# A change to a kernel

A Trainium2 kernel in raw Bass. Each change is traced through the code before it is run; then its result is given, and at the end why.

## The inputs

From the reference program:

~~~python
kernel_name = 'mk_cond_resid_d4_seqx_r4_e9d981'
~~~

The reference program's inputs, by name, type and shape:

~~~text
x: float32 [8, 256, 512]
cond_2048: float32 [8, 512]
L0_cond_b: float32 [512]
L1_cond_coupling: float32 [512, 512]
L1_cond_bias: float32 [512]
L2_cond_Wq: float32 [16, 256, 16]
L2_cond_Wk: float32 [16, 256, 16]
L2_cond_Wv: float32 [16, 256, 16]
L2_cond_Wo: float32 [256, 256]
L3_cond_W_emb: float32 [512, 1024]
L3_cond_b_emb: float32 [1024]
L3_cond_g_norm: float32 [512]
L3_cond_W_qkv: float32 [512, 1536]
L3_cond_g_q: float32 [32]
L3_cond_g_k: float32 [32]
L3_cond_W_out: float32 [512, 512]
~~~

## The kernel

This version passes the check below. Parts that the changes do not touch are left out, as marked.

~~~python
from contextlib import ExitStack
import concourse.bass as bass
from concourse import mybir
F32 = mybir.dt.float32
F16 = mybir.dt.float16
I32 = mybir.dt.int32
ALU = mybir.AluOpType
ACT = mybir.ActivationFunctionType
AX = mybir.AxisListType
RMAX = bass.bass_isa.ReduceOp.max
P = 128
DT = 0.01
H = DT / 2
EPSILON, ALPHA, BETA, CLAMP = 0.08, 0.7, 0.8, 20.0
SHIFT = ALPHA / BETA
RMS_EPS = 1e-6
BIG = 3.0e38
class Signal:
    def __init__(self, sem, per, base=0):
        self.sem, self.per, self.base, self.n = sem, per, base, 0
    def by(self, ins):
        self.n += 1
        ins.then_inc(self.sem, 1)
        return self.n
    def wait(self, eng, turn, n):
        eng.wait_ge(self.sem, turn * self.per + (self.base + n))
def build(nc, x, cond, L0_b, coupling, L1_bias, Wq, Wk, Wv, Wo, W_emb, b_emb, g_norm, W_qkv, g_q, g_k,
          W_out, out):
    B, T, D = x.shape
    TAPS = cond.shape[0]
    C = D // P
    TC = T // P
    CB = C * B
    HEADS, DK = Wq.shape[0], Wq.shape[2]
    DH = g_q.shape[0]
    NH = D // DH
    HPC = P // DH
# ... lines 38 to 40 left out
    with ExitStack() as ctx:
        def sb(name, shape, dt=F32):
            return ctx.enter_context(nc.sbuf_tensor(name, shape, dt))
        def sem(name):
            return ctx.enter_context(nc.semaphore(name))
# ... lines 46 to 48 left out
        c_hi = sb("c_hi", [P, C, D], F16)
        c_lo = sb("c_lo", [P, C, D], F16)
# ... lines 51 to 68 left out
        ebits = sb("ebits", [P, 2], I32)
        pow2 = sb("pow2", [P, 2])
        cs = sb("consts", [P, 10])
        bounds = sb("bounds", [P, 4])
        gains = sb("gains", [P, HPC + 1])
        of_head = sb("of_head", [P, HPC])
        Z = [sb(f"stage{k}_qp", [P, 2 * CB]) for k in range(4)]
        tanh_hl = sb("tanh_hl", [P, C, 2 * B], F16)
        tanh_f = sb("tanh_f", [P, CB])
        qsq = sb("qsq", [P, CB])
        yv = sb("q_minus_beta_p", [P, CB])
        wv_ = sb("linear_part", [P, CB])
        cub = sb("cubic_part", [P, CB])
        q_hd = sb("q_plus_drive", [P, CB])
        q_hd2 = sb("half_q_plus_drive", [P, CB])
        acc_hd = sb("acc_q_drive", [P, CB])
        acc = sb("acc_qp", [P, 2 * CB])
        acc_d = sb("acc_plus_drive", [P, CB])
        beta_p = sb("minus_beta_p", [P, CB])
        q3 = sb("q3_sum", [P, CB])
        qv = sb("q_unclipped", [P, CB])
        p3 = sb("p3_sum", [P, CB])
        q4h = sb("stage3_half_q", [P, CB])
        prod = sb("prod", [P, TAPS * CB])
        half = sb("half_sum", [P, 4 * CB])
# ... lines 94 to 139 left out
        rden3 = sb("rden3", [P, TC, NH])
        xl = [e2[:, j] for j in range(4)]
        bank = [ctx.enter_context(nc.psum_tensor(f"bank{i}", [P, 512], F32)) for i in range(5)]
        psC = ctx.enter_context(nc.psum_tensor("psC", [P, 4, 256], F32))
        bank += [psC[:, 0:2, :].rearrange("p a b -> p (a b)"), psC[:, 2:4, :].rearrange("p a b -> p (a b)")]
        bank.append(ctx.enter_context(nc.psum_tensor("bank7", [P, 512], F32)))
        psS = psC[:, 0:3, 0:CB]
        s_ld = sem("weights_loaded")
        s_lc = sem("coupling_loaded")
        s_lr = sem("rows_loaded")
# ... lines 150 to 160 left out
        s_const = sem("consts_ready")
        s_chi = sem("c_hi_ready")
        s_emb = sem("emb_products")
        s_prm = sem("params_ready")
# ... lines 165 to 168 left out
        s_xe = [sem(f"x_evacuated{j}") for j in range(2)]
        s_pad = sem("pad_cleared")
        s_drv = sem("drive_ready")
        s_q = [sem(f"stage{k}_q_ready") for k in range(4)]
        s_hi = [sem(f"stage{k}_tanh_hi") for k in range(4)]
        s_tf = [sem(f"stage{k}_tanh_f") for k in range(4)]
        s_sq = [sem(f"stage{k}_q_squared") for k in range(4)]
        s_lo = [sem(f"stage{k}_tanh_lo") for k in range(4)]
        s_mm = [sem(f"stage{k}_coupling") for k in range(4)]
        s_pv = sem("p_bounded_above")
        s_qv = sem("q_bounded_above")
        s_clip = sem("q_clipped")
        s_p0 = sem("stage0_p")
        s_p = [None] + [sem(f"stage{k}_p") for k in range(1, 4)]
        s_y = [sem(f"stage{k}_y") for k in range(4)]
        s_acc = sem("stage2_acc")
        s_accd = sem("acc_for_stage3")
        s_hd = [sem("stage0_q_plus_drive"), None, None, sem("stage3_acc_plus_drive")]
        s_w = [sem(f"stage{k}_linear") for k in range(4)]
        s_b = [sem(f"stage{k}_addend") for k in range(4)]
        s_tr = sem("trace_done")
        s_vm = sem("v_bound_parts_ready")
        s_vs = sem("v_scale_ready")
        s_vma = sem("v_bound_parts_all")
        block = ctx.enter_context(nc.Block())
        def r8(a):
            return a.rearrange("p (c b) -> p c b", b=B)
        def signal(name, per):
            return Signal(sem(name), per, 1)
        def tail_signals():
            return dict(
# ... lines 200 to 218 left out
        S = tail_signals()
        MAX_ROW, KEY_SCORES, WEIGHTED, HEAD_TURNED, L2_OUT = 0, (2, 4), 6, 8, 10
        @block.sync
        def _(sp):
            for signal_ in (s_xt, *s_xe, *(one_.sem for one_ in S.values())):
                sp.sem_inc(signal_, 1)
            sp.dma_start(coup, coupling.rearrange("(c p) m -> p c m", p=P)).then_inc(s_lc, 16)
            one = lambda a: a.rearrange("(o d) -> o d", o=1)
            sp.dma_start(rows[0:B, :], cond).then_inc(s_lr, 16)
# ... lines 228 to 230 left out
            for r, v in ((13, g_q), (14, g_k)):
                sp.dma_start(rows[r:r + 1, :].rearrange("o (h d) -> o h d", d=DH),
                             one(v).unsqueeze(1).to_broadcast([1, NH, DH])).then_inc(s_lr, 16)
            with sp.Fori(0, B // 2) as i:
                for j in range(4):
# ... lines 236 to 246 left out
            def masks(f):
                S["st"].wait(sp, f, 0)
                row = cond[bass.ds(f, 1), :]
                sp.dma_start(hmask[:], row.to_broadcast([DK, D])).then_inc(S["hm"].sem, 16)
                sp.dma_start(k2t[32:33, :], row).then_inc(S["hm"].sem, 16)
            def store(b):
                for tc in range(TC):
                    S["res"].wait(sp, b, tc + 1)
                    sp.dma_start(out[bass.ds(b, 1), tc * P:(tc + 1) * P, :].rearrange("o t d -> (o t) d"),
                                 res[:, tc]).then_inc(S["stored"].sem, 16)
# ... lines 257 to 309 left out
            def batch_params(f):
                S["xnt"].wait(pool, f, 0)
                S["h2"].wait(pool, f, 0)
                S["par"].by(g.tensor_copy(par[:], params[:, bass.ds(f, 1), :].rearrange("p o c -> p (o c)")))
            def x3_rms(f):
                S["ms"].wait(pool, f, 1)
                S["r3"].by(g.tensor_tensor(r3[:], ms3[:], halves[:, 0:TC], ALU.pow))
            def back(b):
                S["x3"].wait(pool, b, 2)
                S["rs"].wait(pool, b, 0)
                S["keep"].by(g.tensor_tensor(x3k, x3, ones[:].unsqueeze(2).to_broadcast([P, TC, D]), ALU.mult))
                for i in range(4):
                    S["hm3"].wait(pool, b, i + 1)
                    S["hr"].by(g.tensor_tensor(hr[:, i], hms[:, i], halves[:], ALU.pow))
# ... lines 324 to 331 left out
        def _(act):
            a = nc.scalar
            with act.Fori(0, B // 2) as i:
                for j in (1, 3):
# ... lines 336 to 339 left out
                    a.copy(dst[:, bass.ds(bb, 1)].rearrange("p o c t -> p (o c) t"),
                           bank[j][:].rearrange("p (c t) -> p c t", c=C)).then_inc(s_xe[1], 1)
            a.preload_act_table(ACT.Tanh)
            act.wait_ge(s_const, 1)
            scale = []
            for j in range(3):
                reg = act.alloc_register(f"tanh_scale{j}")
                act.reg_load(reg, cs[0:1, j:j + 1].bitcast(I32))
                scale.append(reg)
            with act.Fori(0, T) as t:
                step = act.snap(t + 1)
                for k in range(4):
                    src, s = ((q3[:], scale[2]), (Z[1][:, 0:CB], scale[0]), (Z[2][:, 0:CB], scale[0]),
                              (q4h[:], scale[1]))[k]
                    act.wait_ge(s_q[k], step)
                    a.activation(tanh_hl[:, :, 0:B], r8(src), ACT.Tanh, scale=s).then_inc(s_hi[k], 1)
                    a.activation(tanh_f[:], src, ACT.Tanh, scale=s).then_inc(s_tf[k], 1)
                    if k == 0:
                        act.wait_ge(s_clip, step)
                        a.activation(qsq[:], Z[0][:, 0:CB], ACT.Square, scale=scale[0]).then_inc(s_sq[0], 1)
                        a.activation(trace[:, bass.ds(t * CB, CB)], Z[0][:, 0:CB], ACT.Copy)
                    else:
                        a.activation(qsq[:], src, ACT.Square, scale=s).then_inc(s_sq[k], 1)
            act.wait_ge(s_clip, T + 1)
            a.activation(trace[:, T * CB:(T + 1) * CB], Z[0][:, 0:CB], ACT.Copy).then_inc(s_tr, 1)
            a.preload_act_table(ACT.Exp)
            act.wait_ge(s_vs, 1)
            def x2_first(f):
                S["xtr"].wait(act, f, 1)
                S["x3"].wait(act, f, 0)
                S["x2"].by(a.copy(x2[:, 0], bank[6][:]))
            def queries_values(f):
                S["proj"].wait(act, f, 1)
                S["st"].wait(act, f, 0)
                S["qkv2"].by(a.activation(q2t[0:DK, :], bank[6][0:DK, :], ACT.Copy, scale=SCALE2))
                S["proj"].wait(act, f, 2)
                S["pv"].wait(act, f, 0)
                S["qkv2"].by(a.copy(v2[:, :, 0:DK], bank[7][:, 0:C * DK].rearrange("p (c k) -> p c k", c=C)))
            def max_row(f):
                S["mt"].wait(act, f, 1)
                S["mrow"].by(a.copy(q2t[64:65, :], bank[6][0:1, :]))
            def key_exps(f, n):
                for kc in (2 * n, 2 * n + 1):
                    S["st"].wait(act, f, kc + 1)
                    S["e2"].by(a.activation(e2[:, kc], bank[6 + kc % 2][:], ACT.Exp))
            def head_turned(f):
                S["h2t"].wait(act, f, 1)
                S["h2e"].by(a.copy(head2t[:], bank[7][0:DK, :]))
            def x3_squares(f):
                S["xnp"].wait(act, f, 0)
                for tc in range(TC):
                    S["x3"].wait(act, f, tc + 1)
                    S["ss"].by(a.activation(x3n[:, tc], x3[:, tc], ACT.Square, accum_out=ss3[:, tc:tc + 1]))
            def normed_turned(f, b):
                S["par"].wait(act, f, 1)
                if b is not None:
                    S["qkv"].wait(act, b, 6)
                for dc in range(C):
                    if dc % 2 == 0:
                        S["xnp"].wait(act, f, dc // 2 + 1)
                    S["xnt"].by(a.activation(xnt[:, dc], bank[6 + dc // 2][:, (dc % 2) * T:(dc % 2 + 1) * T],
                                             ACT.Identity, bias=par[:, 8 + dc:9 + dc], scale=par[:, 4 + dc:5 + dc]))
            def back(b, f):
                def squares(i):
                    S["qkv"].wait(act, b, i // 2 * 3 + i % 2 + 1)
                    if i >= 2:
                        S["hs"].wait(act, b, i - 1)
                    S["sqr"].by(a.activation(sqs[i % 2][:], bank[i // 2 * 3 + i % 2][:], ACT.Square))
                def values(tc):
                    S["qkv"].wait(act, b, tc * 3 + 3)
                    S["pv3"].wait(act, b, 0)
                    S["v3"].by(a.activation(v3h[:, tc], bank[tc * 3 + 2][:], ACT.Copy, scale=vscale[:, 0:1]))
# ... lines 412 to 428 left out
                def exps(h):
                    S["m3"].wait(act, b, h + 1)
                    if h >= 2:
                        S["et"].wait(act, b, h - 1)
                    for tc in range(TC):
                        e = a.activation(e3[h % 2][:, tc], bank[h % 2][:, tc * T:(tc + 1) * T], ACT.Exp,
                                         bias=negmax3[:, h % 2, tc:tc + 1],
                                         accum_out=den3[:, tc, h:h + 1])
                    S["e3"].by(e)
# ... lines 438 to 473 left out
        def _(pe):
# ... lines 475 to 496 left out
            for n in range(2 * C):
                for c in range(C):
                    ins = mm(bank[4][:, 64 + n * B:64 + (n + 1) * B], wemb[:, c, n * P:(n + 1) * P], cols[:, c, 0:B],
                             start=(c == 0), stop=(c == C - 1))
            ins.then_inc(s_emb, 1)
            pe.wait_ge(s_fold, 1)
            for c in range(2):
                ins = mm(bank[7][0:DK, 0:T], fold[:], wo2[:, c], start=(c == 0), stop=(c == 1))
            ins.then_inc(s_wos, 1)
            pe.wait_ge(s_chi, 2)
            with pe.Fori(0, T) as t:
                step = pe.snap(t + 1)
                for k in range(4):
                    pe.wait_ge(s_hi[k], step)
                    for kc in range(C):
                        for m in range(C):
                            mm(psC[:, 0, m * B:(m + 1) * B], c_lo[:, kc, m * P:(m + 1) * P], tanh_hl[:, kc, 0:B],
                               start=(kc == 0 and m == 0), stop=False, skip_group_check=True)
                    pe.wait_ge(s_lo[k], step)
                    for m in range(C):
                        for kc in range(C):
                            ins = mm(psC[:, 0:2, m * B:(m + 1) * B], c_hi[:, kc, m * P:(m + 1) * P],
                                     tanh_hl[:, kc, :].rearrange("p (s b) -> p s b", s=2),
                                     start=False, stop=(kc == C - 1 and m == C - 1), skip_group_check=True)
                    ins.then_inc(s_mm[k], 1)
            pe.wait_ge(s_q[0], T + 1)
            def x2_turns(f):
                S["xnt"].wait(pe, f, 0)
                S["x2t"].wait(pe, f, 5)
                for tc in range(TC):
                    for c in range(C):
                        ins = tr(bank[6 + tc][:, c * P:(c + 1) * P], x2t[:, c, tc * P:(tc + 1) * P], ident[:])
                    S["xtr"].by(ins)
            def projections(f):
                S["x2"].wait(pe, f, 2)
                for tc in range(TC):
                    ins = mm(bank[6][:], wqk2[:, tc], x2[:, tc], start=(tc == 0), stop=(tc == TC - 1))
                S["proj"].by(ins)
                for c in range(C):
                    for tc in range(TC):
                        ins = mm(bank[7][:, c * DK:(c + 1) * DK], x2[:, tc, c * P:(c + 1) * P], wv2[:, tc],
                                 start=(tc == 0), stop=(tc == TC - 1))
                S["proj"].by(ins)
            def query_scores(f, n):
                if n == 0:
                    S["qkv2"].wait(pe, f, 2)
                    S["kk"].wait(pe, f, 1)
                    S["hm_done"].wait(pe, f, 2)
                for qc in (2 * n, 2 * n + 1):
                    if qc >= 2:
                        S["mx"].wait(pe, f, qc - 1)
                    S["sc"].by(mm(bank[6 + qc % 2][:], q2t[0:64, qc * P:(qc + 1) * P], k2t[0:64, :], start=True,
                                  stop=True))
            def max_row(f):
                S["mx"].wait(pe, f, 4)
                for qc in range(C):
                    ins = tr(bank[6][0:1, qc * P:(qc + 1) * P], negmax2[:, qc:qc + 1], ident[:])
                S["mt"].by(ins)
            def key_scores(f, n):
                if n == 0:
                    S["mrow"].wait(pe, f, 1)
                for kc in (2 * n, 2 * n + 1):
                    if kc >= 2:
                        S["e2"].wait(pe, f, kc - 1)
                    S["st"].by(mm(bank[6 + kc % 2][:], k2t[0:65, kc * P:(kc + 1) * P], q2t[0:65, :], start=True,
                                  stop=True))
            def weighted_values(f):
                S["e2"].wait(pe, f, 4)
                for qc in range(C):
                    for kc in range(C):
                        ins = mm(bank[6][:, qc * 17:(qc + 1) * 17], e2[:, kc, qc * P:(qc + 1) * P], v2[:, kc],
                                 start=(kc == 0), stop=(kc == C - 1))
                S["pv"].by(ins)
            def head_turned(f):
                S["h2"].wait(pe, f, 3)
                for qc in range(C):
                    ins = tr(bank[7][0:DK, qc * P:(qc + 1) * P], head2[:, qc], ident[:])
                S["h2t"].by(ins)
            def l2_out(f):
                S["h2e"].wait(pe, f, 1)
                for tc in range(TC):
                    S["o2"].by(mm(bank[6 + tc][:], wo_sum[:, tc * P:(tc + 1) * P], head2t[:], start=True, stop=True))
            def normed_turns(f):
                for dc in range(C):
                    for tc in range(TC):
                        S["x3n"].wait(pe, f, tc + 1)
                        ins = tr(bank[6 + dc // 2][:, (dc % 2) * T + tc * P:(dc % 2) * T + (tc + 1) * P],
                                 x3n[:, tc, dc * P:(dc + 1) * P], ident[:])
                    if dc % 2:
                        S["xnp"].by(ins)
            def back(b, f):
                def qkv(m):
                    tc, j = m // 3, m % 3
                    for dc in range(C):
                        ins = mm(bank[m][:], xnt[:, dc, tc * P:(tc + 1) * P], wqkv[:, dc, j * D:(j + 1) * D],
                                 start=(dc == 0), stop=(dc == C - 1))
                    S["qkv"].by(ins)
                def qk_turns(i):
                    S["qkn"].wait(pe, b, i + 1)
                    if i == 2:
                        S["v3l"].wait(pe, b, 1)
                    for c in range(C):
                        ins = tr(bank[i // 2 * 3 + i % 2][:, c * P:(c + 1) * P], qkn[i % 2][:, c * P:(c + 1) * P],
                                 ident[:])
                    S["qkp"].by(ins)
# ... lines 602 to 624 left out
                def scores(h):
                    c = h // HPC
                    if h >= 2:
                        S["e3"].wait(pe, b, h - 1)
                    for tc in range(TC):
                        ins = mm(bank[h % 2][:, tc * T:(tc + 1) * T], qth[h % HPC][:, c, tc * P:(tc + 1) * P],
                                 kt[:, c, :], start=True, stop=True)
                    S["s3"].by(ins)
                def turn(h):
                    S["e3"].wait(pe, b, h + 1)
                    if h >= 2:
                        S["etl"].wait(pe, b, h - 1)
                        S["eth"].wait(pe, b, h - 1)
                    for kc in range(TC):
                        for tc in range(TC):
                            ins = tr(bank[2 + h % 2][:, kc * T + tc * P:kc * T + (tc + 1) * P],
                                     e3[h % 2][:, tc, kc * P:(kc + 1) * P], ident[:])
                    S["et"].by(ins)
                def pv(h):
                    S["etl"].wait(pe, b, h + 1)
                    for tc in range(TC):
                        for n, (kc, e, vv) in enumerate((kc, e, vv) for e, vv in
                                                        ((e3t_lo, v3h), (e3t_hi, v3l), (e3t_hi, v3h))
                                                        for kc in range(TC)):
                            ins = mm(bank[4 + tc][:, h * DH:(h + 1) * DH], e[h % 2][:, kc, tc * P:(tc + 1) * P],
                                     vv[:, kc, h * DH:(h + 1) * DH], start=(n == 0), stop=(n == 3 * TC - 1))
                    S["pv3"].by(ins)
# ... lines 652 to 703 left out
        def _(dve):
            v = nc.vector
            STT = v.scalar_tensor_tensor
            chain = [0]
            def link(ins):
                chain[0] += 1
                ins.then_inc(s_vec0, 1)
                dve.wait_ge(s_vec0, chain[0])
            dve.wait_ge(s_lc, 16)
            v.tensor_reduce(cmax[:, 0:1], coup.rearrange("p c m -> p (c m)"), AX.X, ALU.max,
                            apply_absolute_value=True).then_inc(s_cm, 1)
            dve.wait_ge(s_colp, 1)
            v.tensor_copy(cols[:].rearrange("p c r -> p (c r)"), bank[4][:, 0:64]).then_inc(s_cols, 1)
# ... lines 717 to 723 left out
            for n, (src, f) in enumerate(((two_e, 2.0 ** -14), (two_e, 2.0 ** -13), (two_e, 2.0 ** -14 / 3),
# ... lines 725 to 727 left out
                                          (two_e, 2.0 ** -14 / H))):
                v.tensor_scalar(cs[:, n:n + 1], src, f, None, ALU.mult)
            link(v.tensor_scalar(pow2[:, 1:2], two_me, 2.0 ** 14, None, ALU.mult))
            v.tensor_copy(taps[:].rearrange("p k (c b) -> p k c b", b=B),
                          cols[:, :, 0:TAPS].rearrange("p c k -> p k c").unsqueeze(3).to_broadcast([P, TAPS, C, B]))
            link(v.tensor_scalar(neg_bias[:], cols[:, :, 9], -1.0, SHIFT, ALU.mult, ALU.add))
            link(v.tensor_tensor(cmaxb[:], cols[:, :, 8], neg_bias[:], ALU.subtract))
            v.tensor_copy(r8(conv_bias[:]), cmaxb[:].unsqueeze(2).to_broadcast([P, C, B]))
            v.tensor_copy(h_sigma[:], cs[:, 3:4].to_broadcast([P, CB])).then_inc(s_par, 1)
            v.memset(bounds[:, 0:1], BIG)
            v.memset(bounds[:, 1:2], -BIG)
            v.memset(bounds[:, 2:3], BIG)
            link(v.memset(bounds[:, 3:4], -BIG))
            link(v.tensor_scalar(r8(Z[0][:, 0:CB]), cols[:, :, 0:B], pow2[:, 1:2], None, ALU.mult))
            v.tensor_scalar(q3[:], Z[0][:, 0:CB], 3.0, None, ALU.mult)
            link(v.tensor_scalar(p3[:], Z[0][:, 0:CB], cs[:, 8:9], None, ALU.add))
            link(v.tensor_scalar(p3[:], p3[:], 3.0, None, ALU.mult))
            link(v.tensor_reduce(of_head[:], ident[:].rearrange("p (r j) -> p r j", j=DH), AX.X, ALU.add))
            link(v.tensor_scalar(gains[:, HPC:HPC + 1], cols[:, 0, 14:15], SCALE3, None, ALU.mult))
            link(v.tensor_scalar(gains[:, 0:HPC], of_head[:], cols[:, 0, 13:14], None, ALU.mult))
            v.tensor_reduce(fold[:], ident[:].rearrange("p (a j) -> p j a", j=DK), AX.X, ALU.add).then_inc(s_fold, 1)
            with dve.Fori(0, B // 2) as i:
                for j in (0, 2):
# ... lines 751 to 756 left out
            for mc in range(C):
# ... lines 758 to 760 left out
                ins = v.tensor_tensor(c_lo[:, mc], coup_t[:, mc], c_hi[:, mc], ALU.subtract)
            ins.then_inc(s_chi, 1)
            dve.wait_ge(s_emb, 1)
            emb = bank[4][:, 64:64 + 2 * CB].rearrange("p (n b) -> p n b", b=B)
# ... lines 765 to 768 left out
            link(v.tensor_tensor(pr[:, 4:8], emb[:, 0:4], bc(11), ALU.add))
            link(v.tensor_scalar(pr[:, 4:8], pr[:, 4:8], 1.0, None, ALU.add))
            v.tensor_tensor(pr[:, 4:8], pr[:, 4:8], bc(10), ALU.mult).then_inc(s_prm, 1)
            dve.wait_ge(s_prm, 1)
            dve.wait_ge(s_ld, 16 * 7)
            v.tensor_reduce(vmax[:, 0:1], params[:, :, 4:12], AX.XY, ALU.max,
                            apply_absolute_value=True)
            link(v.tensor_reduce(wvmax[:], wqkv[:, :, 2 * D:3 * D], AX.X, ALU.max, apply_absolute_value=True))
            v.tensor_reduce(vmax[:, 1:2], wvmax[:], AX.X, ALU.max).then_inc(s_vm, 1)
            dve.wait_ge(s_wos, 1)
            link(v.tensor_copy(wo_sum[:], bank[7][0:DK, 0:T]))
            v.tensor_scalar(q3[:], Z[0][:, 0:CB], 3.0, None, ALU.mult).then_inc(s_chi, 1)
            v.tensor_scalar(cs[:, 9:10], two_e, 2.0 ** -14 / H, None, ALU.mult).then_inc(s_const, 1)
            dve.wait_ge(s_chi, 2)
            dve.wait_ge(s_const, 1)
            v.tensor_copy(yv[:], q3[:]).then_inc(s_q[0], 1)
            def reduced(k, step):
                dve.wait_ge(s_b[k], step)
                dve.wait_ge(s_mm[k], step)
                v.tensor_reduce((Z[1][:, 0:CB], Z[2][:, 0:CB], q4h[:], q3[:])[k], psS.rearrange("p s c -> p c s"),
                                AX.X, ALU.add).then_inc(s_q[(k + 1) % 4], 1)
            def clip_q(step):
                v.tensor_scalar(p3[:], p3[:], 1.0 / 3.0, bounds[:, 2:3], ALU.mult, ALU.min).then_inc(s_pv, 1)
                dve.wait_ge(s_q[0], step)
                v.tensor_scalar(qv[:], q3[:], 1.0 / 3.0, bounds[:, 0:1], ALU.mult, ALU.min).then_inc(s_qv, 1)
                dve.wait_ge(s_qv, step)
                v.tensor_scalar(Z[0][:, 0:CB], qv[:], bounds[:, 1:2], None, ALU.max).then_inc(s_clip, 1)
            def addend(k, step, dr):
                q, p = Z[k][:, 0:CB], Z[k][:, CB:2 * CB]
                if k in (1, 2):
                    dve.wait_ge(s_q[k], step)
                    STT(yv[:], p, -BETA, q, ALU.mult, ALU.add).then_inc(s_y[k], 1)
                    if k == 1:
                        v.tensor_tensor(acc[:], Z[1][:], Z[0][:], ALU.subtract)
                    else:
                        STT(acc[:], Z[2][:], 2.0, acc[:], ALU.mult, ALU.add).then_inc(s_acc, 1)
                if k == 3:
                    dve.wait_ge(s_q[3], step)
                    dve.wait_ge(s_accd, step)
                    STT(acc_hd[:], q4h[:], 2.0, acc_d[:], ALU.mult, ALU.add).then_inc(s_hd[3], 1)
                    STT(yv[:], q4h[:], 2.0, beta_p[:], ALU.mult, ALU.add).then_inc(s_y[3], 1)
                dve.wait_ge(s_tf[k], step)
                v.tensor_tensor(tanh_hl[:, :, B:2 * B], r8(tanh_f[:]), tanh_hl[:, :, 0:B],
                                ALU.subtract).then_inc(s_lo[k], 1)
                if k == 0:
                    dve.wait_ge(s_pv, step)
                    v.tensor_scalar(Z[0][:, CB:2 * CB], p3[:], bounds[:, 3:4], None, ALU.max).then_inc(s_p0, 1)
                    dve.wait_ge(s_clip, step)
                    dve.wait_ge(s_drv, step)
                    v.tensor_tensor(q_hd[:], dr, q, ALU.add).then_inc(s_hd[0], 1)
                    dve.wait_ge(s_p0, step)
                    STT(yv[:], p, -BETA, q, ALU.mult, ALU.add).then_inc(s_y[0], 1)
                dve.wait_ge(s_sq[k], step)
                STT(cub[:], qsq[:], 3.0, q if k < 3 else q4h[:], ALU.subtract, ALU.mult)
                if k == 0:
                    dve.wait_ge(s_hd[0], step)
                if k == 3:
                    dve.wait_ge(s_hd[3], step)
                STT(wv_[:], p, -H, (q_hd, q_hd, q_hd2, acc_hd)[k][:], ALU.mult, ALU.add).then_inc(s_w[k], 1)
                dve.wait_ge(s_y[k], step)
                if k < 3:
                    STT(Z[k + 1][:, CB:2 * CB], yv[:], (1, 1, 2)[k] * H * EPSILON, Z[0][:, CB:2 * CB],
                        ALU.mult, ALU.add).then_inc(s_p[k + 1], 1)
                else:
                    STT(p3[:], yv[:], H * EPSILON, acc[:, CB:2 * CB], ALU.mult, ALU.add)
                dve.wait_ge(s_w[k], step)
                STT(psC[:, 2, 0:CB], cub[:], -(1, 1, 1, 2)[k] * H / 3, wv_[:], ALU.mult,
                    ALU.add).then_inc(s_b[k], 1)
                if k == 0:
                    STT(q_hd2[:], q, 0.5, dr, ALU.mult, ALU.add)
                if k == 1:
                    v.tensor_copy(bounds[:], cs[:, 4:8])
                if k == 2:
                    dve.wait_ge(s_p[3], step)
                    v.tensor_scalar(beta_p[:], Z[3][:, CB:2 * CB], -BETA, None, ALU.mult)
                    dve.wait_ge(s_acc, step)
                    v.tensor_tensor(acc_d[:], dr, acc[:, 0:CB], ALU.add)
                    v.tensor_tensor(acc[:, CB:2 * CB], Z[3][:, CB:2 * CB], acc[:, CB:2 * CB],
                                    ALU.add).then_inc(s_accd, 1)
            def stages(step, dr):
                clip_q(step)
                for k in range(3):
                    addend(k, step, dr)
                    reduced(k, step)
                addend(3, step, dr)
            stages(1, drive[:, 0])
            with dve.Fori(0, T - 1) as t:
                step = dve.snap(t + 1)
                after = dve.snap(t + 2)
                reduced(3, step)
                stages(after, drive[:, bass.ds(t + 1, 1), :].rearrange("p o c -> p (o c)"))
            reduced(3, T)
            clip_q(T + 1)
            dve.wait_ge(s_vma, 2)
            link(v.tensor_scalar(vscale[:, 1:2], vmax[:, 2:3], (D ** 0.5 + 1) * 1.01 * D, vmax[:, 3:4], ALU.mult,
                                 ALU.mult))
            link(v.tensor_scalar(vscale[:, 1:2], vscale[:, 1:2], 2.0 ** -100, 2.0 ** 100, ALU.max, ALU.min))
            link(v.tensor_scalar(vbits[:, 0:1], vscale[:, 1:2].bitcast(I32), 0x7F800000, None, ALU.bitwise_and))
            link(v.tensor_scalar(vbits[:, 1:2], vbits[:, 0:1], -1.0, float(254 << 23), ALU.mult, ALU.add))
            v.tensor_scalar(vscale[:, 0:1], vbits[:, 1:2].bitcast(F32), 2.0 ** 14, None,
                            ALU.mult).then_inc(s_vs, 1)
# ... lines 870 to 885 left out
            def x2_second(f):
                S["xtr"].wait(dve, f, 2)
                S["x2"].by(v.tensor_copy(x2[:, 1], bank[7][:]))
            def keys(f):
                S["proj"].wait(dve, f, 1)
                S["qkv2"].wait(dve, f, 1)
                S["hm"].wait(dve, f, 32)
                S["kk"].by(v.tensor_tensor(k2t[0:DK, :], bank[6][32:32 + DK, :], hmask[:], ALU.mult))
            def query_maxima(f, n):
                for qc in (2 * n, 2 * n + 1):
                    S["sc"].wait(dve, f, qc + 1)
                    S["mx"].by(v.tensor_reduce(negmax2[:, qc:qc + 1], bank[6 + qc % 2][:], AX.X, ALU.max, negate=True))
            def head(f):
                S["pv"].wait(dve, f, 1)
                O = bank[6][:, 0:C * 17].rearrange("p (c k) -> p c k", k=17)
                S["h2"].by(v.reciprocal(rden2[:], O[:, :, DK]))
                S["par"].wait(dve, f, 1)
                S["h2"].wait(dve, f, 1)
                S["h2"].by(v.tensor_tensor(rmask2[:], rden2[:], par[:, 0:C], ALU.mult))
                S["h2"].wait(dve, f, 2)
                S["h2"].by(v.tensor_tensor(head2[:], O[:, :, 0:DK], rmask2[:].unsqueeze(2).to_broadcast([P, C, DK]),
                                           ALU.mult))
            def x3_sum(f):
                S["keep"].wait(dve, f, 0)
                for tc in range(TC):
                    S["o2"].wait(dve, f, tc + 1)
                    S["x3"].by(v.tensor_tensor(x3[:, tc], bank[6 + tc][:], x2[:, tc], ALU.add))
            def x3_mean(f):
                S["ss"].wait(dve, f, 2)
                S["ms"].by(v.tensor_scalar(ms3[:], ss3[:], 1.0 / D, RMS_EPS, ALU.mult, ALU.add))
            def x3_normed(f):
                S["r3"].wait(dve, f, 1)
                S["xnp"].wait(dve, f, 0)
                for tc in range(TC):
                    S["x3n"].by(v.tensor_scalar(x3n[:, tc], x3[:, tc], r3[:, tc:tc + 1], None, ALU.mult))
            def back(b, f):
                def head_queries(tc):
                    S["qkt"].wait(dve, b, 3 * tc + 2)
                    for r in (2, 3):
                        S["qkt2"].by(v.tensor_scalar(qth[r][:, :, tc * P:(tc + 1) * P],
                                                     bank[tc * 3][:].rearrange("p (c t) -> p c t", c=C),
                                                     gains[:, r:r + 1], None, ALU.mult))
                def normed(i):
                    S["sqr"].wait(dve, b, i + 1)
                    S["hs"].by(v.tensor_reduce(hss[:, i], sqs[i % 2][:].rearrange("p (h d) -> p h d", d=DH), AX.X, ALU.add))
                    S["hs"].wait(dve, b, i + 1)
                    S["hm3"].by(v.tensor_scalar(hms[:, i], hss[:, i], 1.0 / DH, RMS_EPS, ALU.mult, ALU.add))
                    S["hr"].wait(dve, b, i + 1)
                    if i >= 2:
                        S["qkp"].wait(dve, b, i - 1)
                    S["qkn"].by(v.tensor_tensor(qkn[i % 2][:].rearrange("p (h d) -> p h d", d=DH),
                                                bank[i // 2 * 3 + i % 2][:].rearrange("p (h d) -> p h d", d=DH),
                                                hr[:, i].unsqueeze(2).to_broadcast([P, NH, DH]), ALU.mult))
                def values_low(tc):
                    S["v3"].wait(dve, b, tc + 1)
                    S["v3l"].by(STT(v3l[:, tc], bank[tc * 3 + 2][:], vscale[:, 0:1], v3h[:, tc], ALU.mult,
                                    ALU.subtract))
# ... lines 943 to 959 left out
                def maxima(h):
                    S["s3"].wait(dve, b, h + 1)
                    S["m3"].by(v.tensor_reduce(negmax3[:, h % 2], bank[h % 2][:].rearrange("p (q k) -> p q k", k=T),
                                               AX.X, ALU.max, negate=True))
# ... lines 964 to 1015 left out
_INS = ["x", "cond_2048", "L0_cond_b", "L1_cond_coupling", "L1_cond_bias", "L2_cond_Wq", "L2_cond_Wk", "L2_cond_Wv",
        "L2_cond_Wo", "L3_cond_W_emb", "L3_cond_b_emb", "L3_cond_g_norm", "L3_cond_W_qkv", "L3_cond_g_q",
        "L3_cond_g_k", "L3_cond_W_out"]
def kernel(**inputs):
# ... lines 1020 to 1025 left out
    for name in _INS:
        a = np.ascontiguousarray(inputs[name])
        arrays[f"in_{name}"] = a
        args.append(nc.dram_tensor(f"in_{name}", a.shape, mybir.dt.from_np(a.dtype), kind="ExternalInput").ap())
    args.append(nc.dram_tensor("out", inputs["x"].shape, mybir.dt.float32, kind="ExternalOutput").ap())
# ... lines 1031 to 1034 left out
~~~

## The check

Each version is built for the chip and then run in the instruction-level simulator with its race detector on. The run must end, and the outputs must be finite and agree with the reference within bounds. A version can fail by a data race, a semaphore race, a deadlock, NaN or inf, wrong values, a read of memory that it has not written, or a refusal by the build. The simulator fills memory that was never written with NaN and refuses most reads of bytes that still belong to an earlier tile. The race detector takes semaphore waits and drains, with what follows from them, as order. Queue order serves between TensorE's matmuls and transposes, except in the row-tile case below; on another engine it does not order a compute instruction's write after an earlier compute instruction's read, whatever the distance. It also counts as data races, when nothing orders them, two engines on one PSUM bank and 32-partition quadrant, reads included; two matmuls from different row tiles of one tiling mode into one bank and quadrant; and two Pool instructions in which different Q7 cores both read or both write the same 16 partitions, the cores being counted from each operand's start partition. A wait on an engine's compute instruction covers its earlier compute instructions. Most reads of SBUF or PSUM bytes last written under another tensor's name are refused, padding included.

## Change 1, to the kernel above

~~~diff
--- before.py
+++ after.py
@@ -69,7 +69,8 @@
         ebits = sb("ebits", [P, 2], I32)
         pow2 = sb("pow2", [P, 2])
         cs = sb("consts", [P, 10])
-        bounds = sb("bounds", [P, 4])
+        upper = sb("upper_qp", [P, 2 * CB])
+        lower = sb("lower_qp", [P, 2 * CB])
         gains = sb("gains", [P, HPC + 1])
         of_head = sb("of_head", [P, HPC])
         Z = [sb(f"stage{k}_qp", [P, 2 * CB]) for k in range(4)]
@@ -81,13 +82,12 @@
         cub = sb("cubic_part", [P, CB])
         q_hd = sb("q_plus_drive", [P, CB])
         q_hd2 = sb("half_q_plus_drive", [P, CB])
-        acc_hd = sb("acc_q_drive", [P, CB])
+        acc_hd = sb("sum_but_slope_3", [P, CB])
         acc = sb("acc_qp", [P, 2 * CB])
         acc_d = sb("acc_plus_drive", [P, CB])
-        beta_p = sb("minus_beta_p", [P, CB])
-        q3 = sb("q3_sum", [P, CB])
-        qv = sb("q_unclipped", [P, CB])
-        p3 = sb("p3_sum", [P, CB])
+        sum3 = sb("qp_times_3", [P, 2 * CB])
+        q3, p3 = sum3[:, 0:CB], sum3[:, CB:2 * CB]
+        unclipped = sb("unclipped_qp", [P, 2 * CB])
         q4h = sb("stage3_half_q", [P, CB])
         prod = sb("prod", [P, TAPS * CB])
         half = sb("half_sum", [P, 4 * CB])
@@ -140,10 +140,12 @@
         rden3 = sb("rden3", [P, TC, NH])
         xl = [e2[:, j] for j in range(4)]
         bank = [ctx.enter_context(nc.psum_tensor(f"bank{i}", [P, 512], F32)) for i in range(5)]
-        psC = ctx.enter_context(nc.psum_tensor("psC", [P, 4, 256], F32))
-        bank += [psC[:, 0:2, :].rearrange("p a b -> p (a b)"), psC[:, 2:4, :].rearrange("p a b -> p (a b)")]
-        bank.append(ctx.enter_context(nc.psum_tensor("bank7", [P, 512], F32)))
-        psS = psC[:, 0:3, 0:CB]
+        psC = ctx.enter_context(nc.psum_tensor("psC", [P, 6, 256], F32))
+        bank += [psC[:, 2 * i:2 * i + 2, :].rearrange("p a b -> p (a b)") for i in range(3)]
+        HALF = CB // 2
+        CH = C // 2
+        ps_half = [psC[:, 0:3, 0:HALF], psC[:, 3:6, 0:HALF]]
+        ps_prod = [psC[:, 0:2, 0:HALF], psC[:, 4:6, 0:HALF]]
         s_ld = sem("weights_loaded")
         s_lc = sem("coupling_loaded")
         s_lr = sem("rows_loaded")
@@ -169,21 +171,18 @@
         s_xe = [sem(f"x_evacuated{j}") for j in range(2)]
         s_pad = sem("pad_cleared")
         s_drv = sem("drive_ready")
-        s_q = [sem(f"stage{k}_q_ready") for k in range(4)]
-        s_hi = [sem(f"stage{k}_tanh_hi") for k in range(4)]
-        s_tf = [sem(f"stage{k}_tanh_f") for k in range(4)]
+        s_q, s_hi, s_tf, s_lo, s_mm = ([[sem(f"stage{k}_{name}_half{x}") for x in range(2)] for k in range(4)]
+                                       for name in ("q", "tanh_hi", "tanh_f", "tanh_lo", "coupling"))
         s_sq = [sem(f"stage{k}_q_squared") for k in range(4)]
-        s_lo = [sem(f"stage{k}_tanh_lo") for k in range(4)]
-        s_mm = [sem(f"stage{k}_coupling") for k in range(4)]
-        s_pv = sem("p_bounded_above")
-        s_qv = sem("q_bounded_above")
-        s_clip = sem("q_clipped")
-        s_p0 = sem("stage0_p")
+        s_up = sem("qp_bounded_above")
+        s_clip = sem("qp_clipped")
         s_p = [None] + [sem(f"stage{k}_p") for k in range(1, 4)]
-        s_y = [sem(f"stage{k}_y") for k in range(4)]
-        s_acc = sem("stage2_acc")
-        s_accd = sem("acc_for_stage3")
-        s_hd = [sem("stage0_q_plus_drive"), None, None, sem("stage3_acc_plus_drive")]
+        s_y = [sem(f"stage{k}_y") for k in range(3)]
+        s_acc = [None, sem("stage1_acc"), sem("stage2_acc")]
+        s_accd = sem("acc_plus_drive")
+        s_accp = sem("acc_p_ready")
+        s_hd = [sem("stage0_q_plus_drive"), None, None, sem("stage3_acc_plus_slope")]
+        s_hd2 = sem("half_q_plus_drive")
         s_w = [sem(f"stage{k}_linear") for k in range(4)]
         s_b = [sem(f"stage{k}_addend") for k in range(4)]
         s_tr = sem("trace_done")
@@ -349,11 +348,14 @@
             with act.Fori(0, T) as t:
                 step = act.snap(t + 1)
                 for k in range(4):
-                    src, s = ((q3[:], scale[2]), (Z[1][:, 0:CB], scale[0]), (Z[2][:, 0:CB], scale[0]),
+                    src, s = ((q3, scale[2]), (Z[1][:, 0:CB], scale[0]), (Z[2][:, 0:CB], scale[0]),
                               (q4h[:], scale[1]))[k]
-                    act.wait_ge(s_q[k], step)
-                    a.activation(tanh_hl[:, :, 0:B], r8(src), ACT.Tanh, scale=s).then_inc(s_hi[k], 1)
-                    a.activation(tanh_f[:], src, ACT.Tanh, scale=s).then_inc(s_tf[k], 1)
+                    for x in range(2):
+                        act.wait_ge(s_q[k][x], step)
+                        a.activation(tanh_hl[:, CH * x:CH * (x + 1), 0:B], r8(src)[:, CH * x:CH * (x + 1)], ACT.Tanh,
+                                     scale=s).then_inc(s_hi[k][x], 1)
+                        a.activation(tanh_f[:, HALF * x:HALF * (x + 1)], src[:, HALF * x:HALF * (x + 1)], ACT.Tanh,
+                                     scale=s).then_inc(s_tf[k][x], 1)
                     if k == 0:
                         act.wait_ge(s_clip, step)
                         a.activation(qsq[:], Z[0][:, 0:CB], ACT.Square, scale=scale[0]).then_inc(s_sq[0], 1)
@@ -507,19 +509,34 @@
             with pe.Fori(0, T) as t:
                 step = pe.snap(t + 1)
                 for k in range(4):
-                    pe.wait_ge(s_hi[k], step)
-                    for kc in range(C):
-                        for m in range(C):
-                            mm(psC[:, 0, m * B:(m + 1) * B], c_lo[:, kc, m * P:(m + 1) * P], tanh_hl[:, kc, 0:B],
-                               start=(kc == 0 and m == 0), stop=False, skip_group_check=True)
-                    pe.wait_ge(s_lo[k], step)
-                    for m in range(C):
-                        for kc in range(C):
-                            ins = mm(psC[:, 0:2, m * B:(m + 1) * B], c_hi[:, kc, m * P:(m + 1) * P],
-                                     tanh_hl[:, kc, :].rearrange("p (s b) -> p s b", s=2),
-                                     start=False, stop=(kc == C - 1 and m == C - 1), skip_group_check=True)
-                    ins.then_inc(s_mm[k], 1)
-            pe.wait_ge(s_q[0], T + 1)
+                    def lows(x, y):
+                        for kc in range(CH * x, CH * (x + 1)):
+                            for m in range(CH):
+                                mm(ps_prod[y][:, y, m * B:(m + 1) * B],
+                                   c_lo[:, kc, (CH * y + m) * P:(CH * y + m + 1) * P], tanh_hl[:, kc, 0:B],
+                                   start=(kc == 0 and m == 0), stop=False, skip_group_check=True)
+                    def highs(x, y):
+                        for m in range(CH):
+                            for kc in range(CH * x, CH * (x + 1)):
+                                both = tanh_hl[:, kc, :].rearrange("p (s b) -> p s b", s=2)
+                                ins = mm(ps_prod[y][:, :, m * B:(m + 1) * B],
+                                         c_hi[:, kc, (CH * y + m) * P:(CH * y + m + 1) * P], both,
+                                         start=False, stop=(kc == C - 1 and m == CH - 1), skip_group_check=True)
+                        return ins
+                    pe.wait_ge(s_hi[k][0], step)
+                    lows(0, 0)
+                    pe.wait_ge(s_q[k][1], step)
+                    lows(0, 1)
+                    pe.wait_ge(s_hi[k][1], step)
+                    lows(1, 0)
+                    pe.wait_ge(s_lo[k][0], step)
+                    highs(0, 0)
+                    highs(0, 1)
+                    pe.wait_ge(s_lo[k][1], step)
+                    highs(1, 0).then_inc(s_mm[k][0], 1)
+                    lows(1, 1)
+                    highs(1, 1).then_inc(s_mm[k][1], 1)
+            pe.wait_ge(s_q[0][1], T + 1)
             def x2_turns(f):
                 S["xnt"].wait(pe, f, 0)
                 S["x2t"].wait(pe, f, 5)
@@ -734,14 +751,12 @@
             link(v.tensor_tensor(cmaxb[:], cols[:, :, 8], neg_bias[:], ALU.subtract))
             v.tensor_copy(r8(conv_bias[:]), cmaxb[:].unsqueeze(2).to_broadcast([P, C, B]))
             v.tensor_copy(h_sigma[:], cs[:, 3:4].to_broadcast([P, CB])).then_inc(s_par, 1)
-            v.memset(bounds[:, 0:1], BIG)
-            v.memset(bounds[:, 1:2], -BIG)
-            v.memset(bounds[:, 2:3], BIG)
-            link(v.memset(bounds[:, 3:4], -BIG))
+            v.memset(upper[:], BIG)
+            v.memset(lower[:], -BIG)
             link(v.tensor_scalar(r8(Z[0][:, 0:CB]), cols[:, :, 0:B], pow2[:, 1:2], None, ALU.mult))
-            v.tensor_scalar(q3[:], Z[0][:, 0:CB], 3.0, None, ALU.mult)
-            link(v.tensor_scalar(p3[:], Z[0][:, 0:CB], cs[:, 8:9], None, ALU.add))
-            link(v.tensor_scalar(p3[:], p3[:], 3.0, None, ALU.mult))
+            v.tensor_scalar(q3, Z[0][:, 0:CB], 3.0, None, ALU.mult)
+            link(v.tensor_scalar(p3, Z[0][:, 0:CB], cs[:, 8:9], None, ALU.add))
+            link(v.tensor_scalar(p3, p3, 3.0, None, ALU.mult))
             link(v.tensor_reduce(of_head[:], ident[:].rearrange("p (r j) -> p r j", j=DH), AX.X, ALU.add))
             link(v.tensor_scalar(gains[:, HPC:HPC + 1], cols[:, 0, 14:15], SCALE3, None, ALU.mult))
             link(v.tensor_scalar(gains[:, 0:HPC], of_head[:], cols[:, 0, 13:14], None, ALU.mult))
@@ -777,88 +792,104 @@
             v.tensor_reduce(vmax[:, 1:2], wvmax[:], AX.X, ALU.max).then_inc(s_vm, 1)
             dve.wait_ge(s_wos, 1)
             link(v.tensor_copy(wo_sum[:], bank[7][0:DK, 0:T]))
-            v.tensor_scalar(q3[:], Z[0][:, 0:CB], 3.0, None, ALU.mult).then_inc(s_chi, 1)
+            v.tensor_scalar(q3, Z[0][:, 0:CB], 3.0, None, ALU.mult).then_inc(s_chi, 1)
             v.tensor_scalar(cs[:, 9:10], two_e, 2.0 ** -14 / H, None, ALU.mult).then_inc(s_const, 1)
             dve.wait_ge(s_chi, 2)
             dve.wait_ge(s_const, 1)
-            v.tensor_copy(yv[:], q3[:]).then_inc(s_q[0], 1)
-            def reduced(k, step):
-                dve.wait_ge(s_b[k], step)
-                dve.wait_ge(s_mm[k], step)
-                v.tensor_reduce((Z[1][:, 0:CB], Z[2][:, 0:CB], q4h[:], q3[:])[k], psS.rearrange("p s c -> p c s"),
-                                AX.X, ALU.add).then_inc(s_q[(k + 1) % 4], 1)
-            def clip_q(step):
-                v.tensor_scalar(p3[:], p3[:], 1.0 / 3.0, bounds[:, 2:3], ALU.mult, ALU.min).then_inc(s_pv, 1)
-                dve.wait_ge(s_q[0], step)
-                v.tensor_scalar(qv[:], q3[:], 1.0 / 3.0, bounds[:, 0:1], ALU.mult, ALU.min).then_inc(s_qv, 1)
-                dve.wait_ge(s_qv, step)
-                v.tensor_scalar(Z[0][:, 0:CB], qv[:], bounds[:, 1:2], None, ALU.max).then_inc(s_clip, 1)
+            for x in range(2):
+                v.tensor_copy(yv[:, 0:1], q3[:, 0:1]).then_inc(s_q[0][x], 1)
+            def reduced(k, x, step):
+                if x == 0:
+                    dve.wait_ge(s_b[k], step)
+                dve.wait_ge(s_mm[k][x], step)
+                v.tensor_reduce((Z[1], Z[2], q4h, sum3)[k][:, HALF * x:HALF * (x + 1)],
+                                ps_half[x].rearrange("p s c -> p c s"), AX.X,
+                                ALU.add).then_inc(s_q[(k + 1) % 4][x], 1)
+            def clip_above(step):
+                dve.wait_ge(s_q[0][0], step)
+                dve.wait_ge(s_q[0][1], step)
+                STT(unclipped[:], sum3[:], 1.0 / 3.0, upper[:], ALU.mult, ALU.min).then_inc(s_up, 1)
+            def clip_below(step):
+                dve.wait_ge(s_up, step)
+                v.tensor_tensor(Z[0][:], unclipped[:], lower[:], ALU.max).then_inc(s_clip, 1)
+            def low_part(k, x, step):
+                dve.wait_ge(s_tf[k][x], step)
+                c = slice(CH * x, CH * (x + 1))
+                v.tensor_tensor(tanh_hl[:, c, B:2 * B], r8(tanh_f[:])[:, c], tanh_hl[:, c, 0:B],
+                                ALU.subtract).then_inc(s_lo[k][x], 1)
             def addend(k, step, dr):
                 q, p = Z[k][:, 0:CB], Z[k][:, CB:2 * CB]
-                if k in (1, 2):
-                    dve.wait_ge(s_q[k], step)
-                    STT(yv[:], p, -BETA, q, ALU.mult, ALU.add).then_inc(s_y[k], 1)
-                    if k == 1:
-                        v.tensor_tensor(acc[:], Z[1][:], Z[0][:], ALU.subtract)
-                    else:
-                        STT(acc[:], Z[2][:], 2.0, acc[:], ALU.mult, ALU.add).then_inc(s_acc, 1)
-                if k == 3:
-                    dve.wait_ge(s_q[3], step)
-                    dve.wait_ge(s_accd, step)
-                    STT(acc_hd[:], q4h[:], 2.0, acc_d[:], ALU.mult, ALU.add).then_inc(s_hd[3], 1)
-                    STT(yv[:], q4h[:], 2.0, beta_p[:], ALU.mult, ALU.add).then_inc(s_y[3], 1)
-                dve.wait_ge(s_tf[k], step)
-                v.tensor_tensor(tanh_hl[:, :, B:2 * B], r8(tanh_f[:]), tanh_hl[:, :, 0:B],
-                                ALU.subtract).then_inc(s_lo[k], 1)
                 if k == 0:
-                    dve.wait_ge(s_pv, step)
-                    v.tensor_scalar(Z[0][:, CB:2 * CB], p3[:], bounds[:, 3:4], None, ALU.max).then_inc(s_p0, 1)
+                    clip_above(step)
+                    low_part(0, 0, step)
+                    clip_below(step)
+                    low_part(0, 1, step)
                     dve.wait_ge(s_clip, step)
                     dve.wait_ge(s_drv, step)
                     v.tensor_tensor(q_hd[:], dr, q, ALU.add).then_inc(s_hd[0], 1)
-                    dve.wait_ge(s_p0, step)
                     STT(yv[:], p, -BETA, q, ALU.mult, ALU.add).then_inc(s_y[0], 1)
+                if k in (1, 2):
+                    dve.wait_ge(s_q[k][0], step)
+                    dve.wait_ge(s_q[k][1], step)
+                    STT(yv[:], p, -BETA, q, ALU.mult, ALU.add).then_inc(s_y[k], 1)
+                    low_part(k, 0, step)
+                    if k == 1:
+                        v.tensor_tensor(acc[:], Z[1][:], Z[0][:], ALU.subtract).then_inc(s_acc[1], 1)
+                    else:
+                        dve.wait_ge(s_acc[1], step)
+                        STT(acc[:], Z[2][:], 2.0, acc[:], ALU.mult, ALU.add).then_inc(s_acc[2], 1)
+                    low_part(k, 1, step)
+                if k == 3:
+                    dve.wait_ge(s_q[3][0], step)
+                    dve.wait_ge(s_q[3][1], step)
+                    dve.wait_ge(s_accd, step)
+                    STT(acc_hd[:], q4h[:], 2.0, acc_d[:], ALU.mult, ALU.add).then_inc(s_hd[3], 1)
+                    low_part(3, 0, step)
+                    STT(acc[:, CB:2 * CB], p, 1.0 - H * EPSILON * BETA, acc[:, CB:2 * CB], ALU.mult,
+                        ALU.add).then_inc(s_accp, 1)
+                    low_part(3, 1, step)
                 dve.wait_ge(s_sq[k], step)
                 STT(cub[:], qsq[:], 3.0, q if k < 3 else q4h[:], ALU.subtract, ALU.mult)
-                if k == 0:
-                    dve.wait_ge(s_hd[0], step)
-                if k == 3:
-                    dve.wait_ge(s_hd[3], step)
+                if k in (0, 3):
+                    dve.wait_ge(s_hd[k], step)
+                if k == 2:
+                    dve.wait_ge(s_hd2, step)
                 STT(wv_[:], p, -H, (q_hd, q_hd, q_hd2, acc_hd)[k][:], ALU.mult, ALU.add).then_inc(s_w[k], 1)
-                dve.wait_ge(s_y[k], step)
                 if k < 3:
+                    dve.wait_ge(s_y[k], step)
                     STT(Z[k + 1][:, CB:2 * CB], yv[:], (1, 1, 2)[k] * H * EPSILON, Z[0][:, CB:2 * CB],
                         ALU.mult, ALU.add).then_inc(s_p[k + 1], 1)
                 else:
-                    STT(p3[:], yv[:], H * EPSILON, acc[:, CB:2 * CB], ALU.mult, ALU.add)
+                    dve.wait_ge(s_accp, step)
+                    STT(p3, q4h[:], 2 * H * EPSILON, acc[:, CB:2 * CB], ALU.mult, ALU.add)
                 dve.wait_ge(s_w[k], step)
-                STT(psC[:, 2, 0:CB], cub[:], -(1, 1, 1, 2)[k] * H / 3, wv_[:], ALU.mult,
-                    ALU.add).then_inc(s_b[k], 1)
-                if k == 0:
-                    STT(q_hd2[:], q, 0.5, dr, ALU.mult, ALU.add)
-                if k == 1:
-                    v.tensor_copy(bounds[:], cs[:, 4:8])
-                if k == 2:
-                    dve.wait_ge(s_p[3], step)
-                    v.tensor_scalar(beta_p[:], Z[3][:, CB:2 * CB], -BETA, None, ALU.mult)
-                    dve.wait_ge(s_acc, step)
-                    v.tensor_tensor(acc_d[:], dr, acc[:, 0:CB], ALU.add)
-                    v.tensor_tensor(acc[:, CB:2 * CB], Z[3][:, CB:2 * CB], acc[:, CB:2 * CB],
-                                    ALU.add).then_inc(s_accd, 1)
+                STT(psC[:, 2:4, 0:HALF], cub[:].rearrange("p (x c) -> p x c", x=2), -(1, 1, 1, 2)[k] * H / 3,
+                    wv_[:].rearrange("p (x c) -> p x c", x=2), ALU.mult, ALU.add).then_inc(s_b[k], 1)
             def stages(step, dr):
-                clip_q(step)
                 for k in range(3):
                     addend(k, step, dr)
-                    reduced(k, step)
+                    reduced(k, 0, step)
+                    if k == 0:
+                        STT(q_hd2[:], Z[0][:, 0:CB], 0.5, dr, ALU.mult, ALU.add).then_inc(s_hd2, 1)
+                    if k == 2:
+                        dve.wait_ge(s_acc[2], step)
+                        v.tensor_tensor(acc_d[:], dr, acc[:, 0:CB], ALU.add).then_inc(s_accd, 1)
+                    reduced(k, 1, step)
                 addend(3, step, dr)
             stages(1, drive[:, 0])
+            for t_, (q_bound, p_bound) in ((upper, (cs[:, 4:5], cs[:, 6:7])), (lower, (cs[:, 5:6], cs[:, 7:8]))):
+                link(v.tensor_copy(t_[:, 0:CB], q_bound.to_broadcast([P, CB])))
+                link(v.tensor_copy(t_[:, CB:2 * CB], p_bound.to_broadcast([P, CB])))
             with dve.Fori(0, T - 1) as t:
                 step = dve.snap(t + 1)
                 after = dve.snap(t + 2)
-                reduced(3, step)
+                reduced(3, 0, step)
+                reduced(3, 1, step)
                 stages(after, drive[:, bass.ds(t + 1, 1), :].rearrange("p o c -> p (o c)"))
-            reduced(3, T)
-            clip_q(T + 1)
+            reduced(3, 0, T)
+            reduced(3, 1, T)
+            clip_above(T + 1)
+            clip_below(T + 1)
             dve.wait_ge(s_vma, 2)
             link(v.tensor_scalar(vscale[:, 1:2], vmax[:, 2:3], (D ** 0.5 + 1) * 1.01 * D, vmax[:, 3:4], ALU.mult,
                                  ALU.mult))
~~~

### Trace

1. The hunks, in order.
- SBUF: `bounds` becomes `upper`, `lower` [P, 2*CB]; `q3`, `p3` become the halves of `sum3`; `unclipped` replaces `qv`; `beta_p` goes.
- PSUM: `psC` grows to [P, 6, 256] and takes in `bank7`; new views `ps_half`, `ps_prod`.
- Semaphores: `s_q`, `s_hi`, `s_tf`, `s_lo`, `s_mm` get two halves; new `s_up`, `s_acc[1]`, `s_accp`, `s_hd2`; `s_pv`, `s_qv`, `s_p0`, `s_y[3]` go.
- ScalarE: both tanh per half.
- TensorE: `lows`, `highs` per input half x and output half y.
- VectorE setup: memsets of `upper`, `lower`; two seeds of `s_q[0][x]`.
- VectorE loop: `reduced`, the clips, `low_part`, `addend`, `stages` rewritten; the bound copy leaves the loop; `dve.wait_ge(s_p[3], step)` is removed.

2. PSUM layout. A row of `psC` is 256 fp32, 1 KiB. Rows 0-1 are `bank[5]`, rows 2-3 `bank[6]`, rows 4-5 `bank[7]`; 5 + 3 = 8 banks. `ps_prod[0]` lies in bank 5, `ps_prod[1]` in bank 7, the addend `psC[:, 2:4, 0:HALF]` in bank 6, which only VectorE touches in the loop. With C = 4 (`emb[:, 0:4]`), CH = 2. `lows(x, y)` adds into slot y: row 0 for y = 0, row 5 for y = 1. The reduce sums all three rows, so the slot does not alter the sum.

3. Accumulation flags. `start=(kc == 0 and m == 0)` is true once in `lows(0, 0)` (bank 5) and once in `lows(0, 1)` (bank 7), the first matmul in each. The Trainium skill, PSUM — Partial Sum Buffer, states that such a matmul clears the written-bits of the whole bank and that later ones overwrite where the bit is clear. So m = 1 at kc = 0 overwrites, and `highs(0, 1)` overwrites row 4 at kc = 0, then adds. `lows(1, 1)` adds onto row 5. Each product is counted once.

4. TensorE against the VectorE reduces. Can `lows(0, 0)` of stage k write bank 5 while `reduced(k-1, 0)` reads it? It waits `s_hi[k][0]`, which ScalarE raises after `act.wait_ge(s_q[k][0], step)`, raised by that reduce. Bank 7: `pe.wait_ge(s_q[k][1], step)` stands before `lows(0, 1)`. In the other direction, `s_mm[k][0]` rides on `highs(1, 0)`, the last write to bank 5; `lows(1, 1)` and `highs(1, 1)` then write bank 7 alone, and `reduced(k, 1)` waits `s_mm[k][1]`. After the loop, `pe.wait_ge(s_q[0][1], T + 1)` covers both last reduces before banks 6 and 7 are reused.

5. Counts. `s_q[0][x]` is 1 from the seed, t+1 after `reduced(3, x, t)`, T+1 at the end. `s_up`, `s_clip` reach `step` per step and T+1 last, which meets `act.wait_ge(s_clip, T + 1)`. Cycle test at step 1, k = 0: `low_part(0, 0)` needs `s_tf[0][0]`, needing only the seed; `clip_below` follows; ScalarE waits `s_clip` after both halves. No cycle. The two seeds both write `yv[:, 0:1]` with no wait between them: a write after a write on one in-order queue, which the check does not list as unordered. It stays a small risk.

6. `tanh_hl`, `tanh_f`. ScalarE rewrites half 0 after `s_q[k+1][0]`, which follows `s_mm[k][0]`, raised before `lows(1, 1)` and `highs(1, 1)`. Those read only kc = 2, 3, half 1. ScalarE rewrites half 1 after `s_q[k+1][1]`, which follows `s_mm[k][1]`. The low parts follow `s_tf[k+1][x]`. `qsq` is rewritten after `s_q[k+1][x]`, a later VectorE instruction than the `cub` read. All ordered.

7. VectorE against itself, stage 0 and 1. `unclipped`: `s_up`. `Z[0]` read after `s_clip`. `clip_above` reads `p3`, written in `addend(3)` before the reduces, covered by the `s_q[0][x]` waits. `clip_below` rewrites `Z[0]`, which ScalarE read in the previous step; `low_part(0, 0)` just before waits `s_tf[0][0]`, a later ScalarE instruction. `reduced(3, x)` rewrites `q3`, last read by ScalarE at k = 0, covered by `s_tf[1][x]`. At T+1 no `low_part` precedes, but `s_tf[3][1]` at step T covers the trace copy. `q_hd2` is read after `s_hd2`.

8. `acc` in stage 2 and 3. `acc` at k = 2 waits `s_acc[1]`; `acc_d` waits `s_acc[2]`; `acc_hd` waits `s_accd`. The new `STT(acc[:, CB:2 * CB], p, ...)` reads `Z[3]` p, written in `addend(2)`. The wait on `s_p[3]` is gone: is the read open? `dve.wait_ge(s_b[2], step)` and `dve.wait_ge(s_q[3][1], step)` are on later VectorE instructions and cover it. `p3` waits `s_accp`. At k = 1 of the next step the write of `acc` follows the `s_b[3]` wait.

9. Arithmetic of stage 3. Old: p3 = Hε(2·q4h − β·Z3p) + Z3p + acc_p. New: acc_p + (1 − Hεβ)·Z3p + 2Hε·q4h. Equal. The `wv_` line reads `p` = Z3p and not `acc`.

10. Bounds. Old: `bounds` was ±BIG for the first clip and `cs[:, 4:8]` from k = 1 of step 1. New: `upper` takes columns 4 and 6, `lower` 5 and 7, after `stages(1, ...)`, before the second clip. Same mapping. The reads at step 1 precede waits on `s_up` and `s_clip`; `link` orders the copies before the loop. The memsets are covered by the following `link`.

11. The four new `link` calls. `chain[0]` is a build-time count, and the calls stand outside `dve.Fori`, so each runs once; `s_vec0` rises one at a time and the later links after the loop continue the count.

12. Operands. The addend STT has two SBUF inputs and an fp32 PSUM output of shape [P, 2, HALF] over rows 2 and 3, one bank. `ps_half[0]` spans banks 5-6, `ps_half[1]` banks 6-7; the old `psS` also spanned two. `bank[7]` was written in setup as a view of `psC`, and its read by the `wo_sum` copy is linked before the seeds. All SBUF inputs start at partition 0.

13. Semaphore count. Added: 20 halves, `s_up`, `s_acc[1]`, `s_accp`, `s_hd2` = 24. Removed: `s_pv`, `s_qv`, `s_p0`, `s_y[3]` = 4. Net 20. The Trainium skill, Trainium Architecture — The Big Picture, gives 256 per core. Most of `tail_signals` is left out, so the total cannot be formed; the printed names number about 50 signals and about 85 others, roughly 135 plus the unseen. The Trainium skill does not say here how many are free to a kernel.

14. Weighing. No printed line gives a certain fault. The riskiest new access is `lows(0, 1)` into bank 7 against `reduced(k-1, 1)`, closed by `pe.wait_ge(s_q[k][1], step)`. Open risks are the semaphore total of step 13 and the twin seed writes of step 5. The forecast is a pass.

Verdict before the run: it passes the check (chance of passing: 62 in 100).

### Result

The version failed with a data race.

~~~text
RaceCondition: Single-core race (core 0)
WRITE(q_minus_beta_p) without proper synchronization with prior op WRITE(q_minus_beta_p) which is DVE instruction #64, but this WRITE is only synchronized with DVE instructions through #63.
Prior Instruction I-2445 : DVE TensorCopy wait:S[consts_ready]>=1 out=[dt.float32@q_minus_beta_p_set:[[32, 128], [1, 1]]] in=[dt.float32@qp_times_3_set:[[64, 128], [1, 1]]]  update:S[stage0_q_half0]++1
Current Instruction I-2446 : DVE TensorCopy out=[dt.float32@q_minus_beta_p_set:[[32, 128], [1, 1]]] in=[dt.float32@qp_times_3_set:[[64, 128], [1, 1]]]  update:S[stage0_q_half1]++1
~~~

## Why change 1 failed

Another version passed the same check. Against the failing version:

~~~diff
--- before.py
+++ after.py
@@ -797,7 +797,7 @@
             dve.wait_ge(s_chi, 2)
             dve.wait_ge(s_const, 1)
             for x in range(2):
-                v.tensor_copy(yv[:, 0:1], q3[:, 0:1]).then_inc(s_q[0][x], 1)
+                v.tensor_copy(yv[:, x:x + 1], q3[:, x:x + 1]).then_inc(s_q[0][x], 1)
             def reduced(k, x, step):
                 if x == 0:
                     dve.wait_ge(s_b[k], step)
~~~

The cause is the seed loop `for x in range(2): v.tensor_copy(yv[:, 0:1], q3[:, 0:1]).then_inc(s_q[0][x], 1)`. Both trips write column 0 of `q_minus_beta_p`. I-2445 (DVE #64) carries the wait on `consts_ready`, which orders VectorE through #63. I-2446 follows with no wait, so nothing covers #64.

The deciding rule comes from the message: on VectorE, queue order does not order a write after an earlier write of the same bytes. This agrees with the check's statement that semaphore waits and drains count as order.

The original kernel had one seed, `v.tensor_copy(yv[:], q3[:])`. The next write of `yv` stood behind `dve.wait_ge(s_p0, step)`, a wait on a later VectorE instruction.

The repair writes `yv[:, x:x + 1]`, columns 0 and 1. The two copies then share no bytes, which removes the reported pair without adding a wait.

The code settles that only the checker objects. Both copies store the same `q3[:, 0:1]`, so either order leaves the same bytes. `STT(yv[:], p, -BETA, q, ...)` at k = 0, behind `dve.wait_ge(s_clip, step)`, overwrites all of `yv` before any read. This was not run on a chip.

The trace in hindsight. Step 5 found the pair and dismissed it: "a write after a write on one in-order queue, which the check does not list as unordered. It stays a small risk." It closed on the absence of a rule and assumed that queue order counts as order on VectorE. The check names semaphore waits and drains as order and grants queue order to TensorE alone. The printed loop shows the fixed slice `yv[:, 0:1]` on both trips, with both `dve.wait_ge` lines before the loop and none inside it.

Step 14 is therefore false in "No printed line gives a certain fault": the pair is unordered on every schedule and comes in setup, before the time loop.

The other open risk, the semaphore total of step 13, recounts to 24 added, 4 removed, net 20. The passing version has the same semaphores and builds, so it was no fault.

To carry over. When a single VectorE instruction that exists to raise a semaphore is repeated in a loop, check whether its output slice moves with the loop index.
